# A change to a kernel

A Trainium2 kernel in Tile for eight cores. Each change is traced through the code before it is run; then its result is given, and at the end why.

## The inputs

From the reference program:

~~~python
kernel_name = 'mk_xattn_ffn_d1_seqx_r4_360664'
~~~

The reference program's inputs, by name, type and shape, before any split over the cores:

~~~text
x: bfloat16 [4, 512, 512]
ctx_1024: bfloat16 [4, 512, 256]
L0_xattn_Wq: bfloat16 [512, 512]
L0_xattn_bq: bfloat16 [512]
L0_xattn_Wk: bfloat16 [256, 512]
L0_xattn_bk: bfloat16 [512]
L0_xattn_Wv: bfloat16 [256, 512]
L0_xattn_bv: bfloat16 [512]
L0_xattn_Wkv_dca: bfloat16 [256, 1024]
L0_xattn_bkv_dca: bfloat16 [1024]
L0_xattn_qn_w: bfloat16 [32]
L0_xattn_qn_b: bfloat16 [32]
L0_xattn_kn_w: bfloat16 [32]
L0_xattn_kn_b: bfloat16 [32]
L0_xattn_kn_dca_w: bfloat16 [32]
L0_xattn_kn_dca_b: bfloat16 [32]
L0_xattn_Wo: bfloat16 [512, 512]
L0_xattn_bo: bfloat16 [512]
L0_ffn_Wr: bfloat16 [512, 7]
L0_ffn_br: bfloat16 [7]
L0_ffn_gate_bias: bfloat16 [7]
L0_ffn_Wup: bfloat16 [7, 512, 512]
L0_ffn_bup: bfloat16 [7, 512]
L0_ffn_Wgate: bfloat16 [7, 512, 512]
L0_ffn_bgate: bfloat16 [7, 512]
L0_ffn_Wdown: bfloat16 [7, 512, 512]
L0_ffn_bdown: bfloat16 [7, 512]
L0_ffn_Wsu: bfloat16 [512, 512]
L0_ffn_bsu: bfloat16 [512]
L0_ffn_Wsg: bfloat16 [512, 512]
L0_ffn_bsg: bfloat16 [512]
L0_ffn_Wsd: bfloat16 [512, 512]
L0_ffn_bsd: bfloat16 [512]
~~~

## The kernel

This version passes the check below. Parts that the changes do not touch are left out, as marked.

~~~python
import contextlib
import numpy as np
import ml_dtypes
import concourse.bass as bass
from concourse.libnrt import PhysicalAddress, TRN2_NUM_CORES_PER_NODE, get_dma_mask_from_physical, logical_to_physical_core_id
import concourse.tile as tile
from concourse import mybir
BF = mybir.dt.bfloat16
F32 = mybir.dt.float32
# ... lines 10 to 16 stand in the diff
        "ctx_1024": (("core_a", "core_b"), None, None),
    }
def _consts():
    p = np.arange(128)
    t = np.zeros((128, C_END), np.float32)
    t[:, C_ID:C_ID + 128] = np.eye(128)
    same = (p[:, None] // 32) == (p[None, :] // 32)
    t[:, C_CEN:C_CEN + 128] = np.eye(128) - same / 32.0
# ... lines 25 to 46 stand in the diff
                                         "bdown", "Wsu", "bsu", "Wsg", "bsg", "Wsd", "bsd")}
    with (
        tc.sbuf_pool(name="wts", bufs=1) as wp,
        tc.sbuf_pool(name="acts", bufs=1) as ap,
        tc.sbuf_pool(name="work", bufs=3) as kp,
        tc.psum_pool(name="ps", bufs=1) as pp,
    ):
        pre = tc.sbuf_pool(name="pre", bufs=1)
        pq = pre.__enter__()
        def big(dt=F32):
            return pp.tile([128, 2, 512], dt, name="big", tag="big", bufs=2)
        def one(shape=(128, 512), dt=F32):
            return pp.tile(list(shape), dt, name="one", tag="one", bufs=4)
        ubuf = [ap.tile([128, 4, 128], BF, name=f"ub{i}") for i in range(2)]
        sbuf = [ap.tile([128, 4, 128], BF, name=f"sb{i}") for i in range(2)]
        wz = ap.tile([128, 512], BF, name="wz")
        nc.vector.memset(wz[:], 0.0)
        wps = one()
        for _ in range(10):
            nc.tensor.matmul(wps[:], wz[:, 0:128], wz[:], start=True, stop=True)
        x_sb = ap.tile([128, 2, 512], BF, name="x_sb")
        y_sb = pq.tile([128, 4, 256], BF, name="y_sb")
        cst = wp.tile([128, C_EARLY], BF, name="cst")
        cst2 = wp.tile([128, C_END - C_EARLY], BF, name="cst2")
        wkv = wp.tile([128, 2, 1024], BF, name="wkv")
# ... lines 72 to 78 stand in the diff
        bd = wp.tile([8, 512], BF, name="bd")
        bo_row = wp.tile([1, 512], BF, name="bo_row")
        wr = wp.tile([128, 4, 16], BF, name="wr")
        rbr = wp.tile([2, 16], BF, name="rbr")
        kt = lambda a: a.rearrange("(k p) d -> p k d", p=128)
        bk_v = W["bk"].rearrange("(g hh two d) -> two g hh d", g=2, hh=4, two=2)
        bv_v = W["bv"].rearrange("(g hh two d) -> two g hh d", g=2, hh=4, two=2)
        nc.vector.memset(wr[:], 0.0)
        nc.vector.memset(rbr[:], 0.0)
        nc.vector.memset(rbr[0:1, 15:16], -3.0e38)
        big_loads = []
        def load(eng, out_ap, in_ap, behind=3):
            d = eng.dma_start(out=out_ap, in_=in_ap)
            if len(big_loads) >= behind:
                dep(tc, d, big_loads[-behind], True)
            big_loads.append(d)
        load(nc.sync, x_sb[:], x_rows(ins["x"]), 9)
        load(nc.scalar, cst[:], cst_d[:, 0:C_EARLY], 9)
        load(nc.sync, y_sb[:], kt(ins["ctx_1024"][0]), 9)
        for i in range(2):
            nc.gpsimd.dma_start(out=rows[4 + 2 * i:6 + 2 * i, :].rearrange("g (hh d) -> g hh d", hh=4),
                                in_=(bk_v, bv_v)[i][0])
# ... lines 101 to 115 stand in the diff
            nc.gpsimd.dma_start(out=rows2[2 * i:2 * i + 2, :].rearrange("g (hh d) -> g hh d", hh=4), in_=v[1])
        nc.gpsimd.dma_start(out=rows2[4:8, :], in_=W["bkv_dca"][512:1024].rearrange("(g p) -> g p", p=128))
        nc.gpsimd.dma_start(out=bo_row[:], in_=W["bo"].unsqueeze(0))
        nc.gpsimd.dma_start(out=wr[:, :, 0:7], in_=F["Wr"].rearrange("(k p) e -> p k e", p=128))
        for o, b in ((0, "br"), (8, "br")):
            nc.gpsimd.dma_start(out=rbr[0:1, o:o + 7], in_=F[b].unsqueeze(0))
        nc.gpsimd.dma_start(out=rbr[1:2, 8:15], in_=F["gate_bias"].unsqueeze(0))
        nc.gpsimd.dma_start(out=frows[0:28, :], in_=F["bup"].rearrange("e (g p) -> (e g) p", p=128))
        nc.gpsimd.dma_start(out=frows[28:32, :], in_=F["bsu"].rearrange("(g p) -> g p", p=128))
# ... lines 125 to 127 left out
        nc.gpsimd.dma_start(out=bd[7:8, :], in_=F["bsd"].unsqueeze(0))
        wall = [wp.tile([128, 8, 4, 512], BF, name=f"wall{j}") for j in range(3)]
        wu, wg, wdn = [[w[:, (e + 7) % 8] for e in range(8)] for w in wall]
        names = [("Wsu", "Wsg", "Wsd", 7)] + [("Wup", "Wgate", "Wdown", e) for e in range(7)]
        for cols in ((0, 1), (2,)):
            for nms in names:
                e = nms[3]
                for j in cols:
                    load(nc.sync, wall[j][:, e], kt(F[nms[j]] if e == 7 else F[nms[j]][e]))
        ident = cst[:, C_ID:C_ID + 128]
        cen = cst[:, C_CEN:C_CEN + 128]
# ... lines 139 to 159 stand in the diff
            nc.vector.bn_aggr(out=out2[:, 0:2], in_=st[:])
            nc.scalar.activation(out=out2[:, 2:3], in_=out2[:, 1:2], func=AF.Ln, bias=eps_ap)
            return nc.scalar.activation(out=out2[:, 3:4], in_=out2[:, 2:3], func=AF.Exp, scale=-0.5)
        yt = pq.tile([128, 2, 512], BF, name="yt")
        xnt = pq.tile([128, 4, 256], BF, name="xnt")
        s4s = []
        for t in range(2):
            s4 = kp.tile([128, 4], F32, name="s4")
            ln_stats(x_sb[:, t, :], eps[:, 0:1], s4)
            s4s.append(s4)
        for k in range(2):
            ps = one((128, 512), BF)
            for t in range(4):
                nc.tensor.transpose(ps[:, t * 128:(t + 1) * 128], y_sb[:, t, k * 128:(k + 1) * 128], ident)
            (nc.vector.tensor_copy if k else nc.scalar.copy)(out=yt[:, k, :], in_=ps[:])
        for t in range(2):
            s4 = s4s[t]
            xn = kp.tile([128, 512], BF, name="xn")
            ap_ins = nc.vector.tensor_scalar(out=xn[:], in0=x_sb[:, t, :], scalar1=s4[:, 0:1], scalar2=s4[:, 3:4],
                                             op0=OP.subtract, op1=OP.mult)
            ps = one((128, 4, 128), BF)
            for k in range(4):
                nc.tensor.transpose(ps[:, k, :], xn[:, k * 128:(k + 1) * 128], ident)
            nc.vector.tensor_copy(out=xnt[:, :, t * 128:(t + 1) * 128], in_=ps[:])
        rt = wp.tile([128, 12], F32, name="rt")
        ps = one((128, 12), BF)
        nc.tensor.transpose(ps[:], rows[:], ident[0:12, 0:12])
        nc.vector.tensor_copy(out=rt[:], in_=ps[:])
        bk_m = [rt[:, 4 + g:5 + g] for g in range(4)]
        wkv_h = wkv[:].rearrange("p k (h two d) -> p k h two d", two=2, d=32)
# ... lines 190 to 309 stand in the diff
        mask = ap.tile([128, 2, 8], BF, name="mask")
# ... lines 311 to 317 stand in the diff
            s = big()
            pt = kp.tile([128, 2, 512], BF, name="pt")
# ... lines 320 to 363 stand in the diff
            pa = pas[t]
            s4 = kp.tile([128, 4], F32, name="s4")
            ln_stats(pa[:], eps[:, 0:1], s4)
            for half in range(2):
                hs = slice(half * 256, (half + 1) * 256)
# ... lines 369 to 374 stand in the diff
            nc.vector.tensor_copy(out=xt2[:, :, t * 128:(t + 1) * 128], in_=ps[:])
        lok = ap.tile([128, 1], BF, name="lok")
# ... lines 377 to 389 stand in the diff
            pcs = pgc[:, 16:40].rearrange("p (a e) -> p a e", a=3)
            nc.tensor.matmul(pg, ones[0:2, :], rbr[:], start=True, stop=False)
            for k in range(4):
                nc.tensor.matmul(pg, xt2[:, k, t * 128:(t + 1) * 128], wr[:, k, :], start=False, stop=(k == 3))
            gt = kp.tile([128, 16], F32, name="gt")
            m8 = kp.tile([128, 8], F32, name="m8")
            mk = kp.tile([128, 8], F32, name="mk")
            zz = kp.tile([128, 8], F32, name="zz")
            sm = kp.tile([128, 3], F32, name="sm")
            nc.vector.tensor_copy(out=gt[:], in_=pg)
            nc.vector.max(out=m8[:], in_=gt[:, 8:16])
            nc.vector.tensor_scalar(out=mask[:, t, :], in0=gt[:, 8:16], scalar1=m8[:, 1:2], scalar2=None, op0=OP.is_ge)
            if t == 0:
                nc.tensor.matmul(pcs[:, 0, :], tri, mask[:, 0, :], start=True, stop=True)
            else:
                nc.tensor.matmul(pcs[:, 1, :], ones, mask[:, 0, :], start=True, stop=False)
                nc.tensor.matmul(pcs[:, 1, :], tri, mask[:, 1, :], start=False, stop=True)
                nc.tensor.matmul(pcs[:, 2, 7:8], ones, lok[:], start=True, stop=True)
                nc.tensor.matmul(pcs[:, 2, 0:7], ones, mask[:, 0, 0:7], start=True, stop=False)
                nc.tensor.matmul(pcs[:, 2, 0:7], ones, mask[:, 1, 0:7], start=False, stop=True)
            nc.vector.tensor_tensor(out=posm[:, t, :], in0=pcs[:, t, :], in1=mask[:, t, :], op=OP.mult)
            if t == 1:
                nc.vector.tensor_scalar(out=cnt[:, 0:7], in0=pcs[:, 2, 0:7], scalar1=1.0, scalar2=128.0, op0=OP.max,
                                        op1=OP.min)
                okc = kp.tile([128, 1], F32, name="okc")
                nc.vector.reduce_max(out=okc[:], in_=pcs[:, 2, 0:7], axis=AX.X)
                last_cnt[0] = nc.vector.scalar_tensor_tensor(out=cnt[:, 7:8], in0=okc[:], scalar=128.0, in1=pcs[:, 2, 7:8],
                                               op0=OP.is_le, op1=OP.mult)
            nc.vector.tensor_scalar(out=mk[:], in0=gt[:, 8:16], scalar1=m8[:, 1:2], scalar2=1.0, op0=OP.is_ge,
                                    op1=OP.subtract)
            nc.vector.scalar_tensor_tensor(out=zz[:], in0=mk[:], scalar=1e30, in1=gt[:, 0:8], op0=OP.mult, op1=OP.add)
            nc.vector.reduce_max(out=sm[:, 2:3], in_=zz[:], axis=AX.X, negate=True)
            ex = nc.scalar.activation(out=zz[:], in_=zz[:], func=AF.Exp, bias=sm[:, 2:3], accum_out=sm[:, 0:1])
            nc.vector.reciprocal(out=sm[:, 1:2], in_=sm[:, 0:1])
            nc.vector.tensor_scalar(out=prob[:, t, 0:7], in0=zz[:, 0:7], scalar1=sm[:, 1:2], scalar2=None, op0=OP.mult)
            nc.gpsimd.tensor_copy(out=pb[:, t, 0:7], in_=prob[:, t, 0:7])
            return ex
        def router_t(t):
            ps = one((8, 128), BF)
            nc.tensor.transpose(ps[:], pb[:, t, :], ident)
# ... lines 430 to 433 left out
        def up0(t):
            pu = one((128, 4, 128))
# ... lines 436 to 439 left out
            with tc.issue_after(last_cnt[0].ins) if t else contextlib.nullcontext():
                nc.vector.tensor_tensor(out=us[:, t], in0=pu[:],
                                        in1=frt[:, 28:32].unsqueeze(2).to_broadcast([128, 4, 128]), op=OP.add)
        def gate0(t, past=False):
            sl = kp.tile([128, 4, 128], BF, name="sl0")
            ph = one((128, 4, 128))
            for i in range(4):
                for k in range(4):
                    nc.tensor.matmul(ph[:, i, :], wg[0][:, k, i * 128:(i + 1) * 128], us[:, t, k, :],
                                     start=(k == 0), stop=(k == 3))
            with tc.issue_after(last_exp.ins) if not past else contextlib.nullcontext():
                for i in range(4):
                    nc.scalar.activation(out=sl[:, i, :], in_=ph[:, i, :], func=AF.Silu, bias=frt[:, 60 + i:61 + i])
            return nc.gpsimd.tensor_mul(out=gs[:, :, t * 128:(t + 1) * 128], in0=sl[:], in1=us[:, t])
        frt = wp.tile([128, 64], F32, name="frt")
        def biases():
# ... lines 456 to 502 stand in the diff
                            mybir.EngineType.Pool, mybir.EngineType.SP], min_val=0,
            max_val=128, skip_runtime_bounds_check_because="clamped to 1..128, or to 0..128, when it is written")
        *ns, fast = ns
        regs_of = {}
        for eng, name in ((nc.tensor, "pe"), (nc.vector, "dve"), (nc.scalar, "act")):
            regs = [eng.shape_register(i) for i in range(7)]
            shapes = [[(1, n)] for n in ns]
            if name == "act":
                regs += [eng.shape_register(7 + i) for i in range(7)]
                shapes += [[(1, n), (128, 4)] for n in ns]
            for i in range(0, len(regs), 4):
                eng.move_shape(regs[i:i + 4], shapes[i:i + 4])
            regs_of[name] = regs
        def sized(name, e, f, aps, kw):
            r = regs_of[name][e - 1]
            return f(**{k: a.shape_from_register(r) for k, a in aps.items()}, **kw)
        def exact_attention(xp):
            parts = ((0, 496), (496, 512))
            tm = xp.tile([128, 2, 512], BF, name="xtm")
# ... lines 522 to 529 stand in the diff
                    in1=cst[:, bass.ds(hh + C_B, 1)].unsqueeze(2).to_broadcast([128, 1, 128]), op=OP.mult)
                s = one()
                nc.tensor.matmul(s[:], qm[:], kT[:, bass.ds(g, 1), :], start=True, stop=True)
                mx = xp.tile([128, 2], F32, name="xmx")
                nl = xp.tile([128, 2], F32, name="xnl")
                p = xp.tile([128, 512], BF, name="xp")
                sc = 32 * float(32 ** -0.5)
                for j, (lo, hi) in enumerate(parts):
                    nc.vector.reduce_max(out=mx[:, j:j + 1], in_=s[:, lo:hi], axis=AX.X)
                nc.vector.tensor_scalar(out=mx[:], in0=mx[:], scalar1=-sc, scalar2=None, op0=OP.mult)
                for j, (lo, hi) in enumerate(parts):
                    nc.scalar.activation(out=p[:, lo:hi], in_=s[:, lo:hi], func=AF.Exp, scale=sc,
                                         bias=mx[:, j:j + 1], accum_out=nl[:, j:j + 1])
                nc.vector.reciprocal(out=nl[:], in_=nl[:])
                for j, (lo, hi) in enumerate(parts):
                    nc.vector.tensor_scalar(out=p[:, lo:hi], in0=p[:, lo:hi], scalar1=nl[:, j:j + 1], scalar2=None,
                                            op0=OP.mult)
                ps = one((128, 4, 128), BF)
                for kt in range(4):
                    nc.tensor.transpose(ps[:, kt, :], p[:, kt * 128:(kt + 1) * 128], ident)
                pT = xp.tile([128, 4, 128], BF, name="xpT")
                nc.vector.tensor_copy(out=pT[:], in_=ps[:])
                po = one((128, 32))
                for j, v in enumerate(vh):
                    nc.tensor.matmul(po[:], pT[:, min(j, 3), :], v, start=(j == 0), stop=(j == 4))
                nc.vector.tensor_copy(out=tm[:].rearrange("p t d -> p (t d)")[:, bass.ds(i * 32, 32)], in_=po[:])
            for t in range(2):
                pc = one((128, 4, 128))
                for g in range(4):
                    nc.tensor.matmul(pc[:, g, :], tm[:, t, g * 128:(g + 1) * 128], ident, start=True, stop=True)
                nc.vector.tensor_tensor(out=ctxt[:, t], in0=pc[:],
                                        in1=bvt[:].unsqueeze(2).to_broadcast([128, 4, 128]), op=OP.add)
                residual(t)
                for g in range(4):
                    project(t, g)
        def exact_ffn(xp):
            for t in range(2):
                acc = one()
                nc.tensor.matmul(acc[:], probT[:, t * 128:(t + 1) * 128], bd[:], start=True, stop=True)
                nc.vector.tensor_tensor(out=x1[:, t, :], in0=acc[:], in1=x1[:, t, :], op=OP.add)
            with tc.For_i(0, 8) as e:
# ... lines 571 to 573 left out
                for w, src, dst, col in ((wall[0], xt2, u, 0), (wall[1], u, h, 32)):
                    ph = big()
                    pv = ph[:].rearrange("p a (b n) -> p (a b) n", b=2)
                    for i in range(4):
                        for k in range(4):
                            nc.tensor.matmul(pv[:, i, :], w[:, bass.ds(e, 1), k, i * 128:(i + 1) * 128], src[:, k, :],
                                             start=(k == 0), stop=(k == 3))
                    nc.vector.tensor_tensor(out=dst[:], in0=pv, in1=frt[:, bass.ds(col + 4 * e, 4)].unsqueeze(
                        2).to_broadcast([128, 4, 256]), op=OP.add)
                nc.scalar.activation(out=s[:], in_=h[:], func=AF.Silu)
                nc.vector.tensor_mul(out=s[:], in0=s[:], in1=u[:])
                for t in range(2):
                    acc = one()
                    for k in range(4):
                        nc.tensor.matmul(acc[:], s[:, k, t * 128:(t + 1) * 128], wall[2][:, bass.ds(e, 1), k, :],
                                         start=(k == 0), stop=(k == 3))
                    nc.vector.scalar_tensor_tensor(out=x1[:, t, :], in0=acc[:], scalar=prob[:, t, bass.ds(e, 1)],
                                                   in1=x1[:, t, :], op0=OP.mult, op1=OP.add)
            for a in (posm, prob, pb, probT, us, gs):
                nc.vector.memset(a[:], 0.0)
        up0(1)
        pre.__exit__(None, None, None)
        with tc.If(fast < 128, name="exact"):
            with tc.sbuf_pool(name="exact", bufs=1) as xp:
# ... lines 598 to 603 stand in the diff
                exact_ffn(xp)
        junk = wp.tile([1, 1], F32, name="junk")
        to_silu = nc.scalar.activation(out=junk[:], in_=posm[0:1, 0, 0:1], func=AF.Silu)
        ffn = tc.sbuf_pool(name="ffn", bufs=2, reuse_waits="tile")
        fp = ffn.__enter__()
        selTs, gTs, sels = {}, {}, {}
        xbuf = [fp.tile([128, 4, 128], BF, name=f"xb{i}", bufs=1) for i in range(2)]
        pss = fp.tile([128, 8], F32, name="pss", bufs=1)
        def gather(e):
            sel = fp.tile([128, 2, 128], BF, name=f"sel{e}", bufs=1)
            for t in range(2):
                nc.vector.tensor_scalar(out=sel[:, t, :], in0=iota, scalar1=posm[:, t, e - 1:e], scalar2=None,
                                        op0=OP.is_equal)
            px = one((128, 4, 128))
# ... lines 618 to 626 left out
        def back(e):
            sel = sels[e]
            px = big()
            for t in range(2):
                nc.tensor.matmul(px[:, 0, t * 128:(t + 1) * 128], sel[:, t, :], ident, start=True, stop=True)
            for t in range(2):
                nc.tensor.matmul(px[:, 0, 256:257], sel[:, t, :], pb[:, t, e - 1:e], start=(t == 0), stop=(t == 1))
            selT = fp.tile([128, 2, 128], BF, name=f"selT{e}", bufs=1)
            nc.scalar.copy(out=selT[:].rearrange("p t n -> p (t n)"), in_=px[:, 0, 0:256])
            nc.vector.tensor_copy(out=pss[:, e:e + 1], in_=px[:, 0, 256:257])
            selTs[e] = selT
        def up(e):
            col = 4 * (e - 1)
            pu = one((128, 4, 128))
# ... lines 641 to 644 left out
            for i in range(4):
                sized("dve", e, nc.vector.tensor_scalar, dict(out=ubuf[e % 2][:, i, :], in0=pu[:, i, :]),
                      dict(scalar1=frt[:, col + i:col + i + 1], scalar2=None, op0=OP.add))
        def gate(e):
            col = 32 + 4 * (e - 1)
            ph = one((128, 4, 128))
# ... lines 651 to 654 left out
            if True:
                for i in range(4):
                    sized("act", e, nc.scalar.activation, dict(out=sbuf[e % 2][:, i, :], in_=ph[:, i, :]),
                          dict(func=AF.Silu, bias=frt[:, col + i:col + i + 1]))
            gT = fp.tile([128, 4, 128], BF, name=f"gT{e}", bufs=1)
# ... lines 660 to 675 left out
        mine = [ap.tile(s, BF, name=f"mine{i}") for i, s in enumerate(shapes)]
        every = [fp.tile([128, 7, s[1] * 256], BF, name=f"every{i}", bufs=1) for i, s in enumerate(shapes)]
# ... lines 678 to 680 left out
        def base(acc, t, c, first):
            cs = slice(c * 256, (c + 1) * 256)
            ts = slice(t * 128, (t + 1) * 128)
            nc.tensor.matmul(acc, probT[:, ts], bd[:, cs], start=first, stop=False, skip_group_check=True)
            for k in range(4):
                nc.tensor.matmul(acc, gs[:, k, ts], wdn[0][:, k, cs], start=False, stop=False, skip_group_check=True)
        def down(e0, c):
            es = [e for e in (e0, e0 + 1) if e < 8]
            pe = big()
            for i, e in enumerate(es):
# ... lines 691 to 693 left out
            eo = fp.tile([128, 512], BF, name="eo", bufs=4)
            for i, e in enumerate(es):
                dst, src = eo[:, i * 256:(i + 1) * 256], pe[:, 0, i * 256:(i + 1) * 256]
                if i == 0:
                    nc.scalar.mul(out=dst, in_=src, mul=pss[:, e:e + 1])
                else:
                    nc.vector.tensor_scalar(out=dst, in0=src, scalar1=pss[:, e:e + 1], scalar2=None, op0=OP.mult)
            return [(e, eo[:, i * 256:(i + 1) * 256]) for i, e in enumerate(es)]
        def scatter(acc, t, eos):
            for e, eo in eos:
                nc.tensor.matmul(acc, selTs[e][:, t, :], eo, start=False, stop=(e == 7), skip_group_check=True)
        acc = one((128, 2, 256))
# ... lines 706 to 714 left out
        accs = [one((128, 256)) for _ in range(2)]
# ... lines 716 to 718 left out
        nc.vector.tensor_tensor(out=mine[0][:], in0=acc[:], in1=x1[:, :, 0:256], op=OP.add)
# ... lines 720 to 723 left out
        for t in range(2):
            scatter(accs[t][:], t, eos)
            nc.vector.tensor_tensor(out=mine[1 + t][:, 0, :], in0=accs[t][:], in1=x1[:, t, 256:512], op=OP.add)
# ... lines 727 to 739 left out
        for i, (ts, cs) in enumerate(((slice(0, 2), slice(0, 256)), (slice(0, 1), slice(256, 512)),
                                      (slice(1, 2), slice(256, 512)))):
# ... lines 742 to 755 left out
def _ap(h):
    return h[tuple(slice(None) for _ in h.shape)]
~~~

## The check

Each version is built for the chip and then run in the instruction-level simulator with its race detector on. The run must end, and the outputs must be finite and agree with the reference within bounds. A version can fail by a data race, a semaphore race, a deadlock, NaN or inf, wrong values, a read of memory that it has not written, or a refusal by the build. The simulator fills memory that was never written with NaN and refuses most reads of bytes that still belong to an earlier tile. Tile gives a tile its slot at its first write; tiles of one tag take their slots in the order in which the code first writes them, while other ready work may be reordered; a deadlock over slots is found when the kernel is built. The race detector takes semaphore waits and drains, with what follows from them, as order. Queue order serves between TensorE's matmuls and transposes, except in the row-tile case below; on another engine it does not order a compute instruction's write after an earlier compute instruction's read, whatever the distance. It also counts as data races, when nothing orders them, two engines on one PSUM bank and 32-partition quadrant, reads included; two matmuls from different row tiles of one tiling mode into one bank and quadrant; and two Pool instructions in which different Q7 cores both read or both write the same 16 partitions, the cores being counted from each operand's start partition. A wait on an engine's compute instruction covers its earlier compute instructions. Most reads of SBUF or PSUM bytes last written under another tensor's name are refused, padding included.

## Change 1, to the kernel above

~~~diff
--- before.py
+++ after.py
@@ -10,7 +10,7 @@
 AF = mybir.ActivationFunctionType
 OP = mybir.AluOpType
 AX = mybir.AxisListType
-C_ID, C_CEN, C_B, C_MASK, C_EARLY, C_TRI, C_ONE, C_IOTA, C_END = 0, 128, 256, 272, 274, 274, 402, 530, 658
+C_ID, C_CEN, C_B, C_EARLY, C_MASK, C_TRI, C_ONE, C_IOTA, C_END = 0, 128, 256, 260, 260, 324, 452, 580, 708
 def input_shard_spec():
     return {
         "x": (("core_a", "core_b"), "hbm", None),
@@ -25,22 +25,15 @@
     t[:, C_TRI:C_TRI + 128] = p[:, None] <= p[None, :]
     t[:, C_ONE:C_ONE + 128] = 1.0
     t[:, C_IOTA:C_IOTA + 128] = p[None, :] + 1
-    for g in range(2):
-        for h in range(8):
-            t[:, C_B + g * 8 + h] = ((p // 32 + 4 * g) == h) / 32.0
-    t[:, C_MASK] = p < 112
-    t[:, C_MASK + 1] = p >= 112
-    e = np.zeros((8, 256), np.float32)
-    for g in range(2):
-        for m in range(128):
-            e[4 * g + m // 32, g * 128 + m] = 1.0
-    return t.astype(ml_dtypes.bfloat16), e.astype(ml_dtypes.bfloat16)
+    for h in range(4):
+        t[:, C_B + h] = (p // 32 == h) / 32.0
+    t[:, C_MASK:C_MASK + 32] = (p < 112)[:, None]
+    t[:, C_MASK + 32:C_MASK + 64] = (p >= 112)[:, None]
+    return t.astype(ml_dtypes.bfloat16)
 def kernel(tc, ins, outs):
     nc = tc.nc
     out = outs[0]
-    cst_np, exp_np = _consts()
-    cst_d = nc.inline_tensor(cst_np, name="cst_tab")
-    exp_d = nc.inline_tensor(exp_np, name="exp_tab")
+    cst_d = nc.inline_tensor(_consts(), name="cst_tab")
     W = {k: _ap(ins["L0_xattn_" + k]) for k in ("Wq", "bq", "Wk", "bk", "Wv", "bv", "Wkv_dca", "bkv_dca",
                                           "qn_w", "qn_b", "kn_w", "kn_dca_w", "Wo", "bo")}
     F = {k: _ap(ins["L0_ffn_" + k]) for k in ("Wr", "br", "gate_bias", "Wup", "bup", "Wgate", "bgate", "Wdown",
@@ -72,7 +65,6 @@
         wd = wp.tile([128, 2, 1024], BF, name="wd")
         wq = wp.tile([128, 4, 512], BF, name="wq")
         wo = wp.tile([128, 4, 512], BF, name="wo")
-        etab = pq.tile([8, 256], BF, name="etab")
         rows = wp.tile([12, 128], BF, name="rows")
         rows2 = wp.tile([12, 128], BF, name="rows2")
         frows = wp.tile([64, 128], BF, name="frows")
@@ -101,15 +93,15 @@
         nc.gpsimd.dma_start(out=rows[8:12, :], in_=W["bkv_dca"][0:512].rearrange("(g p) -> g p", p=128))
         nc.gpsimd.dma_start(out=rows[0:4, :], in_=W["bq"].rearrange("(g p) -> g p", p=128))
         load(nc.scalar, wkv[:, :, 0:512], kt(W["Wk"]), 9)
-        load(nc.sync, wq[:], kt(W["Wq"]), 9)
+        load(nc.sync, wq[:, :, 0:256], kt(W["Wq"][:, 0:256]), 9)
         load(nc.scalar, wd[:, :, 0:512], kt(W["Wkv_dca"][:, 0:512]), 9)
         nc.scalar.preload_act_table_set("natural_log_exp_and_others")
-        load(nc.sync, wkv[:, :, 512:1024], kt(W["Wv"]), 4)
-        nc.gpsimd.dma_start(out=etab[:], in_=exp_d[:, :])
         for i, b in ((8, "qn_b"), (9, "kn_w"), (10, "kn_dca_w"), (11, "qn_w")):
             nc.gpsimd.dma_start(out=rows2[i:i + 1, :].rearrange("a (r d) -> a r d", r=4),
                                 in_=W[b].unsqueeze(0).unsqueeze(0).to_broadcast([1, 4, 32]))
-        load(nc.sync, wd[:, :, 512:1024], kt(W["Wkv_dca"][:, 512:1024]), 4)
+        load(nc.sync, wkv[:, :, 512:1024], kt(W["Wv"]), 9)
+        load(nc.sync, wd[:, :, 512:1024], kt(W["Wkv_dca"][:, 512:1024]), 5)
+        load(nc.sync, wq[:, :, 256:512], kt(W["Wq"][:, 256:512]), 4)
         load(nc.sync, cst2[:], cst_d[:, C_EARLY:C_END], 4)
         load(nc.sync, wo[:], kt(W["Wo"]), 4)
         for i, v in enumerate((bk_v, bv_v)):
@@ -139,21 +131,16 @@
         tri = cst2[:, C_TRI - C_EARLY:C_TRI - C_EARLY + 128]
         ones = cst2[:, C_ONE - C_EARLY:C_ONE - C_EARLY + 128]
         iota = cst2[:, C_IOTA - C_EARLY:C_IOTA - C_EARLY + 128]
-        cmask = cst[:, C_MASK:C_MASK + 2]
+        cmask = cst2[:, C_MASK - C_EARLY:C_MASK - C_EARLY + 64].rearrange("p (m c) -> p m c", m=2)
         eps = wp.tile([128, 2], F32, name="eps")
         nc.vector.memset(eps[:, 0:1], 1e-5)
         nc.vector.memset(eps[:, 1:2], 1e-6)
-        ym3 = pq.tile([128, 2, 128], BF, name="ym3")
-        yd3 = pq.tile([128, 2, 128], BF, name="yd3")
-        nc.vector.memset(ym3[:], 0.0)
-        nc.vector.memset(yd3[:], 0.0)
         prob = ap.tile([128, 2, 8], F32, name="prob")
         pb = ap.tile([128, 2, 8], BF, name="pb")
         nc.vector.memset(prob[:], 1.0)
         nc.vector.memset(pb[:], 1.0)
-        v012 = ap.tile([128, 3, 16, 33], BF, name="v012")
-        v3 = ap.tile([128, 16, 66], BF, name="v3")
-        nc.vector.memset(v012[:, :, :, 32:33], 1.0)
+        v012 = ap.tile([128, 3, 16, 32], BF, name="v012")
+        v3 = ap.tile([128, 2, 16, 32], BF, name="v3")
         def ln_stats(src, eps_ap, out2):
             st = kp.tile([128, 6], F32, name="st")
             nc.vector.bn_stats(out=st[:], in_=src)
@@ -190,120 +177,115 @@
         wk = pq.tile([128, 2, 512], BF, name="wk")
         with tc.issue_after(ap_ins.ins):
             for half in range(2):
-                nc.vector.tensor_copy(
+                (nc.gpsimd if half else nc.vector).tensor_copy(
                     out=wk[:, :, half * 256:(half + 1) * 256].rearrange("p k (h d) -> p k h d", d=32),
                     in_=wkv_h[:, :, half * 8:(half + 1) * 8, 0, :])
-        rawk = pq.tile([128, 4, 512], BF, name="rawk")
-        rawq = pq.tile([128, 4, 256], BF, name="rawq")
-        ck = pq.tile([128, 4, 512], BF, name="ck")
-        cq = pq.tile([128, 4, 256], BF, name="cq")
-        sqk = pq.tile([128, 4, 512], BF, name="sqk")
-        sqq = pq.tile([128, 4, 256], BF, name="sqq")
+        raw = pq.tile([128, 4, 768], BF, name="raw")
+        ckq = pq.tile([128, 4, 768], BF, name="ckq")
+        sq = pq.tile([128, 4, 768], BF, name="sq")
         kT = ap.tile([128, 4, 512], BF, name="kT")
         qT = ap.tile([128, 4, 256], BF, name="qT")
-        nc.vector.tensor_copy(out=ym3[:, :, 0:112], in_=yt[:, :, 384:496])
-        nc.vector.tensor_copy(out=yd3[:, :, 112:128], in_=yt[:, :, 496:512])
-        nc.vector.tensor_copy(out=v3[:, :, 32:33], in_=cmask[:, 0:1].unsqueeze(1).to_broadcast([128, 16, 1]))
-        nc.vector.tensor_copy(out=v3[:, :, 65:66], in_=cmask[:, 1:2].unsqueeze(1).to_broadcast([128, 16, 1]))
         def raw_k(g, act):
-            sl = slice(g * 128, (g + 1) * 128)
             ps = one()
             for k in range(2):
-                nc.tensor.matmul(ps[:, 0:496], wk[:, k, sl], yt[:, k, 0:496], start=(k == 0), stop=(k == 1))
+                nc.tensor.matmul(ps[:, 0:496], wk[:, k, g * 128:(g + 1) * 128], yt[:, k, 0:496], start=(k == 0),
+                                 stop=(k == 1))
             if act:
-                nc.scalar.activation(out=rawk[:, g, 0:496], in_=ps[:, 0:496], func=AF.Identity, bias=bk_m[g])
+                nc.scalar.activation(out=raw[:, g, 0:496], in_=ps[:, 0:496], func=AF.Identity, bias=bk_m[g])
             else:
-                nc.vector.tensor_scalar(out=rawk[:, g, 0:496], in0=ps[:, 0:496], scalar1=bk_m[g], scalar2=None,
+                nc.vector.tensor_scalar(out=raw[:, g, 0:496], in0=ps[:, 0:496], scalar1=bk_m[g], scalar2=None,
                                         op0=OP.add)
-        def raw_q(half):
-            ps = one((128, 2, 256))
-            for i in range(2):
-                g = 2 * half + i
-                for k in range(4):
-                    nc.tensor.matmul(ps[:, i, :], wq[:, k, g * 128:(g + 1) * 128], xnt[:, k, :], start=(k == 0),
-                                     stop=(k == 3))
-            nc.vector.tensor_tensor(out=rawq[:, 2 * half:2 * half + 2, :], in0=ps[:],
-                                    in1=rt[:, 2 * half:2 * half + 2].unsqueeze(2).to_broadcast([128, 2, 256]),
-                                    op=OP.add)
+        def raw_q(g):
+            ps = one((128, 256))
+            for k in range(4):
+                nc.tensor.matmul(ps[:], wq[:, k, g * 128:(g + 1) * 128], xnt[:, k, :], start=(k == 0), stop=(k == 3))
+            nc.vector.tensor_scalar(out=raw[:, g, 512:768], in0=ps[:], scalar1=rt[:, g:g + 1], scalar2=None,
+                                    op0=OP.add)
         def raw_dca():
             ps = one((128, 4, 16))
             for g in range(4):
                 for k in range(2):
                     nc.tensor.matmul(ps[:, g, :], wd[:, k, g * 128:(g + 1) * 128], yt[:, k, 496:512],
                                      start=(k == 0), stop=(k == 1))
-            nc.vector.tensor_tensor(out=rawk[:, :, 496:512], in0=ps[:],
+            nc.vector.tensor_tensor(out=raw[:, :, 496:512], in0=ps[:],
                                     in1=rt[:, 8:12].unsqueeze(2).to_broadcast([128, 4, 16]), op=OP.add)
-        def center_k(half):
-            hs = slice(2 * half, 2 * half + 2)
-            psc = big()
-            for i in range(2):
-                nc.tensor.matmul(psc[:, i, :], cen, rawk[:, 2 * half + i, :], start=True, stop=True)
-            nc.scalar.copy(out=ck[:, hs, :], in_=psc[:])
-            (nc.gpsimd if half else nc.vector).tensor_mul(out=sqk[:, hs, :], in0=ck[:, hs, :], in1=ck[:, hs, :])
-        def center_q(half):
-            hs = slice(2 * half, 2 * half + 2)
-            psc = one((128, 2, 256))
-            nc.tensor.matmul(psc[:], cen, rawq[:, hs, :], start=True, stop=True)
-            nc.scalar.copy(out=cq[:, hs, :], in_=psc[:])
-            (nc.gpsimd if half else nc.vector).tensor_mul(out=sqq[:, hs, :], in0=cq[:, hs, :], in1=cq[:, hs, :])
-        lnv = pq.tile([8, 768], F32, name="lnv")
-        rstd = [pq.tile([8, 768], BF, name=f"rstd{i}") for i in range(2)]
-        def inv_std(half):
-            for lo, hi, sq in ((0, 512, sqk), (512, 768, sqq)):
-                st = one((128, hi - lo))
-                for i in range(2):
-                    nc.tensor.matmul(st[0:8, :], cst[:, C_B + 8 * i:C_B + 8 * i + 8], sq[:, 2 * half + i, :],
-                                     start=(i == 0), stop=(i == 1))
-                nc.scalar.activation(out=lnv[:, lo:hi], in_=st[0:8, :], func=AF.Ln, bias=eps[0:8, 1:2])
-                nc.scalar.activation(out=rstd[half][:, lo:hi], in_=lnv[:, lo:hi], func=AF.Exp, scale=-0.5)
+        def two_parts(early):
+            if early:
+                b = big()
+                return b, b[:, 0, :], b[:, 1, 0:256]
+            return None, one()[:], one((128, 256))[:]
+        def center(g, early):
+            b, pk, pv = two_parts(early)
+            nc.tensor.matmul(pk, cen, raw[:, g, 0:512], start=True, stop=True)
+            nc.tensor.matmul(pv, cen, raw[:, g, 512:768], start=True, stop=True)
+            if early:
+                nc.scalar.copy(out=ckq[:, g, :], in_=b[:].rearrange("p a n -> p (a n)")[:, 0:768])
+            else:
+                nc.scalar.copy(out=ckq[:, g, 0:512], in_=pk)
+                nc.vector.tensor_copy(out=ckq[:, g, 512:768], in_=pv)
+            (nc.vector if early else nc.gpsimd).tensor_mul(out=sq[:, g, :], in0=ckq[:, g, :], in1=ckq[:, g, :])
+        rstd = [pq.tile([128, 6, 128], BF, name=f"rstd{g}") for g in range(4)]
+        def inv_std(g, early):
+            st = one((128, 6, 4))
+            for i in range(6):
+                nc.tensor.matmul(st[:, i, :], sq[:, g, i * 128:(i + 1) * 128], cst[:, C_B:C_B + 4], start=True,
+                                 stop=True)
+            lnv = kp.tile([128, 6, 4], F32, name="lnv")
+            nc.scalar.activation(out=lnv[:], in_=st[:], func=AF.Ln, bias=eps[:, 1:2])
+            r = kp.tile([128, 6, 4], BF, name="r")
+            nc.scalar.activation(out=r[:], in_=lnv[:], func=AF.Exp, scale=-0.5)
+            (nc.vector if early else nc.gpsimd).tensor_copy(
+                out=rstd[g][:].rearrange("p i (h d) -> p (i h) d", h=4),
+                in_=r[:].rearrange("p i h -> p (i h)").unsqueeze(2).to_broadcast([128, 24, 32]))
         rt2 = wp.tile([128, 12], F32, name="rt2")
         bvt = wp.tile([128, 4], F32, name="bvt")
+        cmf = wp.tile([128, 2], F32, name="cmf")
         def vectors2():
             ps = one((128, 12), BF)
             nc.tensor.transpose(ps[:], rows2[:], ident[0:12, 0:12])
             nc.vector.tensor_copy(out=rt2[:], in_=ps[:])
             nc.gpsimd.tensor_add(out=bvt[:], in0=rt2[:, 0:4], in1=rt2[:, 4:8])
             nc.gpsimd.tensor_copy(out=wr[:, :, 8:15], in_=wr[:, :, 0:7])
-        def expand(g):
-            et = etab[:, (g % 2) * 128:(g % 2) * 128 + 128]
-            r = rstd[g // 2]
-            ps = one()
-            nc.tensor.matmul(ps[:], et, r[:, 0:512], start=True, stop=True)
+            nc.gpsimd.tensor_copy(out=cmf[:], in_=cmask[:, :, 0])
+        def expand(g, early):
+            _, pk, pv = two_parts(early)
+            for i in range(6):
+                dst = pk[:, i * 128:(i + 1) * 128] if i < 4 else pv[:, (i - 4) * 128:(i - 3) * 128]
+                nc.tensor.matmul(dst, rstd[g][:, i, :], ident, start=True,
+                                 stop=True)
+            nc.vector.scalar_tensor_tensor(out=qT[:, g, :], in0=pv, scalar=rt2[:, 11:12], in1=ckq[:, g, 512:768],
+                                           op0=OP.mult, op1=OP.mult)
             for lo, hi, w in ((0, 496, 9), (496, 512, 10)):
-                nc.vector.scalar_tensor_tensor(out=kT[:, g, lo:hi], in0=ps[:, lo:hi], scalar=rt2[:, w:w + 1],
-                                               in1=ck[:, g, lo:hi], op0=OP.mult, op1=OP.mult)
-            ps = one((128, 256))
-            nc.tensor.matmul(ps[:], et, r[:, 512:768], start=True, stop=True)
-            nc.vector.scalar_tensor_tensor(out=qT[:, g, :], in0=ps[:], scalar=rt2[:, 11:12], in1=cq[:, g, :],
-                                           op0=OP.mult, op1=OP.mult)
+                nc.vector.scalar_tensor_tensor(out=kT[:, g, lo:hi], in0=pk[:, lo:hi], scalar=rt2[:, w:w + 1],
+                                               in1=ckq[:, g, lo:hi], op0=OP.mult, op1=OP.mult)
             nc.vector.tensor_scalar(out=qT[:, g, :], in0=qT[:, g, :], scalar1=rt2[:, 8:9], scalar2=None, op0=OP.add)
-        def value(t):
-            ps = one()
+        def value(t, half, act):
+            ps = one((128, 8, 32))
+            hs = slice(8 * half, 8 * half + 8)
             for k in range(2):
-                if t < 4:
-                    lhs = yt[:, k, t * 128:(t + 1) * 128] if t < 3 else ym3[:, k, :]
-                    nc.tensor.matmul(ps[:], lhs, wkv_h[:, k, :, 1, :], start=(k == 0), stop=(k == 1))
-                else:
-                    nc.tensor.matmul(ps[:], yd3[:, k, :], wd[:, k, 512:1024], start=(k == 0), stop=(k == 1))
-            dst = v012[:, t, :, 0:32] if t < 3 else (v3[:, :, 0:32] if t == 3 else v3[:, :, 33:65])
-            src = ps[:].rearrange("p (h d) -> p h d", d=32)
-            (nc.vector.tensor_copy if t < 3 else nc.scalar.copy)(out=dst, in_=src)
+                rhs = wkv_h[:, k, hs, 1, :] if t < 4 else wd[:, k, 512 + 256 * half:768 + 256 * half]
+                nc.tensor.matmul(ps[:], yt[:, k, min(t, 3) * 128:min(t, 3) * 128 + 128], rhs, start=(k == 0),
+                                 stop=(k == 1))
+            if t < 3:
+                (nc.scalar.copy if act else nc.vector.tensor_copy)(out=v012[:, t, hs, :], in_=ps[:])
+            elif act:
+                nc.scalar.mul(out=v3[:, t - 3, hs, :], in_=ps[:], mul=cmf[:, t - 3:t - 2])
+            else:
+                nc.vector.tensor_scalar(out=v3[:, t - 3, hs, :], in0=ps[:], scalar1=cmf[:, t - 3:t - 2], scalar2=None,
+                                        op0=OP.mult)
         raw_k(0, True)
-        raw_k(1, True)
         raw_q(0)
         raw_dca()
-        center_k(0)
+        center(0, True)
+        raw_k(1, True)
         raw_q(1)
-        center_q(0)
-        raw_k(2, False)
         vectors2()
-        inv_std(0)
-        raw_k(3, False)
-        center_q(1)
-        center_k(1)
-        expand(0)
-        for t in range(5):
-            value(t)
+        inv_std(0, True)
+        center(1, True)
+        for t in range(3):
+            value(t, 0, True)
+        expand(0, True)
+        inv_std(1, True)
         x1 = ap.tile([128, 2, 512], F32, name="x1")
         xn2 = ap.tile([128, 2, 512], BF, name="xn2")
         xt2 = ap.tile([128, 4, 256], BF, name="xt2")
@@ -311,7 +293,8 @@
         probT = ap.tile([8, 256], BF, name="probT")
         posm = ap.tile([128, 2, 8], F32, name="posm")
         cnt = ap.tile([128, 8], mybir.dt.int32, name="cnt")
-        lall = ap.tile([128, 2, 4, 8], F32, name="lall")
+        rlim = ap.tile([128, 256], F32, name="rlim")
+        nc.gpsimd.memset(rlim[:], 0.0)
         ctxt = ap.tile([128, 2, 4, 128], BF, name="ctxt")
         pos, tms, pas = {}, {}, {}
         def scores(t, g, pr):
@@ -320,44 +303,43 @@
             for kt in range(4):
                 for j in range(2):
                     b = 32 * (2 * pr + j)
-                    nc.tensor.matmul(s[:, j, kt * 128:(kt + 1) * 128],
-                                     kT[b:b + 32, g, kt * 128:(kt + 1) * 128],
+                    nc.tensor.matmul(s[:, j, kt * 128:(kt + 1) * 128], kT[b:b + 32, g, kt * 128:(kt + 1) * 128],
                                      qT[b:b + 32, g, t * 128:(t + 1) * 128], start=True, stop=True)
             nc.scalar.activation(out=pt[:], in_=s[:], func=AF.Exp, scale=float(32 ** -0.5))
             return pt
         def weigh(t, g, pr, pt):
             if pr == 0:
-                pos[t, g] = one()
+                pos[t, g] = one((128, 4, 128))
             po = pos[t, g]
-            for j in range(2):
-                hh = 2 * pr + j
-                h = 4 * g + hh
-                nc.tensor.matmul(po[:, 66 * hh:66 * hh + 66], pt[:, j, 384:512], v3[:, h, :], start=True, stop=False)
-                for kt in range(3):
-                    nc.tensor.matmul(po[:, 66 * hh:66 * hh + 33], pt[:, j, kt * 128:(kt + 1) * 128],
-                                     v012[:, kt, h, :], start=False, stop=(kt == 2))
+            for kt in range(4):
+                jobs = [(0, lambda h: v012[:, kt, h, :] if kt < 3 else v3[:, 0, h, :]),
+                        (1, lambda h: ones[:, 0:32] if kt < 3 else cmask[:, 0, :])]
+                if kt == 3:
+                    jobs += [(2, lambda h: v3[:, 1, h, :]), (3, lambda h: cmask[:, 1, :])]
+                for c, lhs in jobs:
+                    for j in range(2):
+                        hh = 2 * pr + j
+                        nc.tensor.matmul(po[32 * hh:32 * hh + 32, c, :], lhs(4 * g + hh),
+                                         pt[:, j, kt * 128:(kt + 1) * 128], start=(kt == 0 and c == 0),
+                                         stop=(kt == 3), skip_group_check=True)
             if pr == 0:
                 return
-            pov = po[:, 0:264].rearrange("p (h m d) -> p h m d", h=4, m=2)
-            rl = kp.tile([128, 4, 2], F32, name="rl")
-            nc.vector.reciprocal(out=rl[:].unsqueeze(3), in_=pov[:, :, :, 32:33])
-            tm = kp.tile([128, 2, 4, 32], BF, name="tm")
-            nc.vector.tensor_tensor(out=tm[:].rearrange("p m h d -> p h m d"), in0=pov[:, :, :, 0:32],
-                                    in1=rl[:].unsqueeze(3).to_broadcast([128, 4, 2, 32]), op=OP.mult)
-            nc.vector.tensor_copy(out=lall[:, t, g, :].rearrange("p (h m) -> p h m", m=2).unsqueeze(3),
-                                  in_=pov[:, :, :, 32:33])
-            tms[t, g] = tm
+            pov = po[:].rearrange("p (m c) q -> p m c q", m=2)
+            rr = kp.tile([128, 2, 128], F32, name="rr", bufs=2)
+            nc.vector.reciprocal(out=rr[:], in_=pov[:, :, 1, :])
+            tm = kp.tile([128, 2, 128], F32, name="tm", bufs=2)
+            nc.vector.tensor_tensor(out=tm[:], in0=pov[:, :, 0, :], in1=rr[:], op=OP.mult)
+            nc.vector.scalar_tensor_tensor(out=ctxt[:, t, g, :], in0=tm[:, 0, :], scalar=bvt[:, g:g + 1],
+                                           in1=tm[:, 1, :], op0=OP.add, op1=OP.add)
+            rf = rr[:].rearrange("p m q -> p (m q)")
+            rc = kp.tile([128, 256], F32, name="rc", bufs=2)
+            nc.gpsimd.tensor_scalar(out=rc[:], in0=rf, scalar1=1e-15, scalar2=1e15, op0=OP.max, op1=OP.min)
+            nc.gpsimd.tensor_tensor(out=rc[:], in0=rf, in1=rc[:], op=OP.subtract)
+            nc.gpsimd.tensor_add(out=rlim[:], in0=rlim[:], in1=rc[:])
         def residual(t):
             pas[t] = one()
             nc.tensor.matmul(pas[t][:], ident, x_sb[:, t, :], start=True, stop=False)
             nc.tensor.matmul(pas[t][:], ones[0:1, :], bo_row[:], start=False, stop=False)
-        def context(t, g):
-            po = pos[t, g]
-            for m in range(2):
-                nc.tensor.matmul(po[:, 264:392], tms[t, g][:, m].rearrange("p h d -> p (h d)"), ident,
-                                 start=(m == 0), stop=(m == 1))
-            nc.vector.tensor_scalar(out=ctxt[:, t, g, :], in0=po[:, 264:392], scalar1=bvt[:, g:g + 1], scalar2=None,
-                                    op0=OP.add)
         def project(t, g):
             nc.tensor.matmul(pas[t][:], ctxt[:, t, g, :], wo[:, g, :], start=False, stop=(g == 3))
         def norm2(t):
@@ -369,6 +351,7 @@
                 nc.vector.tensor_scalar(out=xn2[:, t, hs], in0=pa[:, hs], scalar1=s4[:, 0:1],
                                         scalar2=s4[:, 3:4], op0=OP.subtract, op1=OP.mult)
             nc.scalar.copy(out=x1[:, t, :], in_=pa[:])
+        def norm2_t(t):
             ps = one((128, 4, 128), BF)
             for k in range(4):
                 nc.tensor.transpose(ps[:, k, :], xn2[:, t, k * 128:(k + 1) * 128], ident)
@@ -377,13 +360,9 @@
         for b in ubuf + sbuf:
             nc.gpsimd.memset(b[:], 0.0)
         def in_range():
-            lr = lall[:].rearrange("p t g h -> p (t g h)")
-            ge = kp.tile([128, 64], F32, name="ge")
-            le = kp.tile([128, 64], F32, name="le")
-            nc.gpsimd.tensor_scalar(out=ge[:], in0=lr, scalar1=1e-15, scalar2=None, op0=OP.is_ge)
-            nc.gpsimd.tensor_scalar(out=le[:], in0=lr, scalar1=1e15, scalar2=None, op0=OP.is_le)
-            nc.gpsimd.tensor_mul(out=ge[:], in0=ge[:], in1=le[:])
-            nc.vector.tensor_reduce(out=lok[:], in_=ge[:], axis=AX.X, op=OP.min)
+            lim = kp.tile([128, 1], F32, name="lim")
+            nc.vector.reduce_sum(out=lim[:], in_=rlim[:], axis=AX.X)
+            nc.vector.tensor_scalar(out=lok[:], in0=lim[:], scalar1=0.0, scalar2=None, op0=OP.is_equal)
         def router(t):
             pgc = one((128, 40))
             pg = pgc[:, 0:16]
@@ -456,47 +435,51 @@
             ps = one((128, 64), BF)
             nc.tensor.transpose(ps[:], frows[:], ident[0:64, 0:64])
             nc.vector.tensor_copy(out=frt[:], in_=ps[:])
-        def warm(po):
-            for _ in range(4):
-                nc.tensor.matmul(po[:, 392:512], wz[:, 0:128], wz[:, 0:120], start=False, stop=False,
-                                 skip_group_check=True)
-        groups = [(0, 0), (0, 1), (1, 0), (0, 2), (0, 3), (1, 1), (1, 2), (1, 3)]
-        pairs = [(t, g, pr) for t, g in groups for pr in range(2)]
-        todo = {i: [] for i in range(-1, 16)}
+        groups = [(0, 0), (1, 0), (0, 1), (0, 2), (0, 3), (1, 1), (1, 2), (1, 3)]
+        chunks = [(t, g, pr) for t, g in groups for pr in range(2)]
+        todo = {i: [] for i in range(16)}
         def at(i, f, *a):
             todo[i].append(lambda: f(*a))
-        at(-1, expand, 1)
-        at(1, inv_std, 1)
-        at(2, residual, 0)
-        at(3, expand, 2)
-        at(5, expand, 3)
+        at(0, value, 3, 0, True)
+        at(0, value, 4, 0, True)
+        at(0, expand, 1, True)
+        at(0, raw_k, 2, False)
+        at(0, raw_q, 2)
+        at(1, center, 2, False)
+        at(1, raw_k, 3, False)
+        at(1, raw_q, 3)
+        at(2, inv_std, 2, False)
+        at(2, center, 3, False)
+        at(3, expand, 2, False)
+        at(3, inv_std, 3, False)
+        for t in range(5):
+            at(4 if t < 3 else 5, value, t, 1, t % 2 == 0)
+        at(5, expand, 3, False)
         at(6, biases)
-        for m, (t, g) in enumerate(groups[:-1]):
-            at(2 * m + 3, context, t, g)
-            if t == 0:
-                at(2 * m + 3, project, t, g)
+        at(8, residual, 0)
+        for g in range(3):
+            at(9, project, 0, g)
+        at(11, project, 0, 3)
         at(11, norm2, 0)
         at(12, residual, 1)
         at(12, project, 1, 0)
+        at(13, norm2_t, 0)
         at(13, project, 1, 1)
-        at(13, router, 0)
+        at(14, router, 0)
         at(14, up0, 0)
         at(15, project, 1, 2)
         at(15, router_t, 0)
-        pts = {0: scores(*pairs[0])}
-        for i, p in enumerate(pairs):
-            for f in todo[i - 1]:
+        pts = {i: scores(*chunks[i]) for i in range(2)}
+        for i, p in enumerate(chunks):
+            if i + 2 < 16:
+                pts[i + 2] = scores(*chunks[i + 2])
+            weigh(*p, pts.pop(i))
+            for f in todo[i]:
                 f()
-            if i + 1 < len(pairs):
-                pts[i + 1] = scores(*pairs[i + 1])
-            weigh(*p, pts.pop(i))
-            warm(pos[p[0], p[1]])
-        for f in todo[15]:
-            f()
-        context(1, 3)
         project(1, 3)
+        norm2(1)
+        norm2_t(1)
         in_range()
-        norm2(1)
         last_exp = router(1)
         _, ns = nc.values_load_multi_w_load_instructions(
             cnt[0:1, 0:8], [mybir.EngineType.PE, mybir.EngineType.Activation, mybir.EngineType.DVE,
@@ -522,8 +505,8 @@
             with tc.For_i(0, 32) as i:
                 t, h = i // 16, i % 16
                 g, hh = h // 4, h % 4
-                vh = [v012[:, kt, bass.ds(h, 1), 0:32] for kt in range(3)]
-                vh += [v3[:, bass.ds(h, 1), lo:lo + 32] for lo in (0, 33)]
+                vh = [v012[:, kt, bass.ds(h, 1), :] for kt in range(3)]
+                vh += [v3[:, m, bass.ds(h, 1), :] for m in range(2)]
                 qm = xp.tile([128, 128], BF, name="xqm")
                 nc.vector.tensor_tensor(
                     out=qm[:].unsqueeze(1), in0=qT[:, bass.ds(g, 1), bass.ds(t * 128, 128)],
@@ -598,6 +581,7 @@
                 exact_attention(xp)
                 for t in range(2):
                     norm2(t)
+                    norm2_t(t)
                 for t in range(2):
                     last_exp = router(t)
                     router_t(t)
~~~

### Trace

1. Hunks in order.
- Constants: `C_B` is now 4 columns wide. `C_MASK` moves to 260 (= `C_EARLY`), 64 wide, in `cst2`. `C_END` is 708. `exp_d` is gone.
- Loads: `etab` is gone, `wq` is loaded in two halves, and queue distances change.
- Setup: `ym3`, `yd3` and the ones columns are dropped. `v012` is [128,3,16,32] and `v3` is [128,2,16,32].
- Normalisation: `raw`, `ckq`, `sq`, `rstd[g]`, `lnv`, `r`, `cmf`; PSUM tags `one` and `big`.
- `value(t, half, act)` writes `v012` and `v3`.
- `weigh` has transposed output in a `one` bank, plus `rr`, `tm`, `rc`, `rlim`. `context` and `lall` are gone.
- `norm2_t` is split off. `in_range` uses `rlim`.
- Schedule: new `groups`, `chunks`, `todo`; scores run two ahead; `warm` is removed.
- Exact path: `vh` indices, `norm2_t`.

2. Constants. `cst2` holds 708 - 260 = 448 columns: mask 0..63, tri 64..191, ones 192..319, iota 320..447. The load `cst_d[:, C_EARLY:C_END]` fills all of them. `exact_attention` reads column `hh + C_B` with hh 0..3, and `_consts` writes `(p // 32 == h) / 32.0` for h 0..3. Closed.

3. Centring and `inv_std`. Is each operand shaped correctly? `sq[:, g, i*128:...]` is stationary [128 channels, 128 positions] and the moving operand has 4 columns, so `st[:, i, :]` is [128,4]. There are six outputs, each with `start=True` and none accumulating later, so the clearing of bits by the next start loses no data. `rstd[g]` broadcasts 24 groups of 32, which is 768 values. `expand` multiplies by `ident` and so transposes back to [channel, position]; i = 0..3 fill `pk` and i = 4, 5 fill `pv`. The numbers agree.

4. Engines on one bank in the late `center`: ScalarE reads `pk` and VectorE reads `pv`. These are two `one` tiles, hence two banks. In the early form only ScalarE reads the `big` tile. GpSimd's operands here are `ckq`, `sq`, `r` and `rstd`, all SBUF and all starting at partition 0. No collision.

5. `weigh` bits. For hh = 0, the c=0, kt=0 matmul has `start=True` on partitions 0..31. By the Trainium skill's page on PSUM, this clears the bank's written bits in that quadrant only. Then c=1, kt=0 with start False finds clear bits and overwrites. At kt=3, c=2 and c=3 overwrite likewise. hh = 1, 2 and 3 each have their own quadrant and their own start. `pr = 1` starts quadrants 2 and 3 without touching 0 and 1. The contraction is 128 rows, so there are no differing row tiles. `(m c)` gives c=0,1 as numerator and denominator of mask 0, and c=2,3 of mask 1. Correct.

6. `scores`: j selects the row tile 32*(2*pr+j) and also the bank `s[:, j, ...]`, so two row tiles never share a bank within one tile. The next use of a slot waits for the Exp that read it. `pt` has `bufs=3`, and trip i holds chunks i, i+1 and i+2, which is three. Fits.

7. Order of first writes against reads in the loop. The body is:
`pts[i + 2] = scores(*chunks[i + 2])`, then `weigh(*p, pts.pop(i))`, then `for f in todo[i]: f()`.
- Keys: `expand(1)` runs in todo 0, and the first scores with g=1 is chunk 4, emitted at i=2. `expand(2)` runs in todo 3, and chunk 6 is emitted at i=4. `expand(3)` runs in todo 5, and chunk 8 is emitted at i=6. All in time.
- Values, heads 8 and up: chunk 6 is weighed at i=6, and half 1 is written in todo 4 and 5. In time.
- Values, heads 0..7: before the loop, `for t in range(3): value(t, 0, True)` writes `v012` only.

8. Who writes `v3` before the weigh of trip 0? Chunk 0 is (0, 0, 0), so h = 0 and 1. At kt=3 its jobs read `v3[:, 0, h, :]` for c=0 and `v3[:, 1, h, :]` for c=2. The only writers of `v3` are the two t >= 3 branches of `value`. The first calls to them are `at(0, value, 3, 0, True)` and `at(0, value, 4, 0, True)`, and `todo[0]` runs after `weigh(*p, pts.pop(0))`. The old setup copies into `v3` are removed and no memset takes their place. Four matmuls (two heads, two masks) therefore read `v3` bytes that nothing earlier in the code wrote.

9. Could reordering rescue it? Dependencies follow the traced order. The read comes first in the code, so the later `value(3, ...)` write to the same bytes becomes a write after a read and waits for the matmuls, not the other way round. The tile also has no slot yet, since its first write lies behind. On every schedule the matmul finds no written `v3`; at best the memory there is NaN fill or an earlier tile's bytes. A cyclic wait on the slot inside the builder is conceivable, but the printed lines do not show one. This suspicion stays open as a failure.

10. Remaining places. Values t=3 and t=4 both use `yt` positions 384..511. The masks `cmf[:, 0:1]` and `cmf[:, 1:2]` are written in `vectors2` before any `value` call. Correct apart from the timing.
`in_range`: `rlim` is set to zero on GpSimd, and each `rc` is an exact zero when the clamp leaves `rr` alone, so `lim` is 0 and `lok` is 1. `tm` and `rr` are fp32 SBUF.
`ctxt` adds `bvt` per partition, and partitions are now channels 32*hh+d, matching `wo[:, g, :]`.

11. Slots of `one` (4). The late `center` takes two while at most one `po` is open. From trip 8 to trip 11 `pas[0]` and one `po` are open, leaving two. `pas[1]` opens at 12, after `norm2(0)` at 11. Tight but served. `project(0, 3)` at 11 follows chunk 9, and `project(1, 2)` at 15 follows chunk 13. These hold.

12. Exact path: `vh` has three `v012` entries and two `v3` entries, with `pT[:, min(j, 3), :]` pairing j=3 and j=4 with the same last position block. That is correct under the masks.

13. Weighing. The arithmetic and the PSUM bits of the new layout hold. The one fault is the position of the todo list after `weigh` in trip 0: `v3` is read before its first write, on every schedule. The forecast is a failure by a read of memory never written. NaN in the sums is the next way it could be reported, and a refusal or cycle at build over the missing slot comes behind that.

Verdict before the run: it reads memory that it has not written, or goes out of bounds (chance of passing: 4 in 100).

### Result

The version read memory that it had not written, or went out of bounds.

~~~text
concourse.bass_interp.WorkerFailure: Worker process crashed during simulation: 1 (exit code 1), 2 (exit code 1), 3 (exit code 1), 4 (exit code 1), 5 (exit code 1), 6 (exit code 1), 7 (exit code 1), 8 (exit code 1)
Worker 1 raised RuntimeError: Attempt to read data for sbuf tensor v3_213 (id: 33) accessed memory that's uninitialized
(The other workers' errors are in this exception's `raised`, and on stderr.)
~~~

## Trying a fix

Step 8 found this fault: the uninitialized `v3_213` is `v3`, which the weigh of chunk 0 reads before `todo[0]` runs `value(3, 0, True)` and `value(4, 0, True)`. Both calls must precede the loop, where `yt`, `wd` and `cmf` are already written in code order.

~~~diff
--- before.py
+++ after.py
@@ -283,5 +283,5 @@
         inv_std(0, True)
         center(1, True)
-        for t in range(3):
+        for t in range(5):
             value(t, 0, True)
         expand(0, True)
@@ -441,6 +441,4 @@
         def at(i, f, *a):
             todo[i].append(lambda: f(*a))
-        at(0, value, 3, 0, True)
-        at(0, value, 4, 0, True)
         at(0, expand, 1, True)
         at(0, raw_k, 2, False)
~~~

Heads 0..7 of both masks of `v3` are now written before chunk 0 is weighed, and half 1 still comes in trips 4 and 5, before chunk 6. The two added `one` tiles are each emptied by ScalarE while no `po` is open, so no slot cycle appears, and SBUF totals stay. What remains is a second fault in the later schedule or left-out lines that the early crash hid. Chance of passing: 86 in 100.

The patched version passed the check.

The run confirms that writing both masks of `v3` for heads 0 to 7 before the loop cures the fault, in the simulator; the patched version was not run on a chip. It adds no order beyond moving two calls, and gives up their place behind the weigh of chunk 0. They now precede `expand(0, True)` too. Between `scores(*chunks[i + 2])` and `weigh` in trip 0 would be another place by the code, untested; so the calls need only precede the weigh of chunk 0, not the loop as the text before the patch says.

## Why change 1 failed

The rule that decides is that a matmul's read of memory never written is refused; it comes from the stated check. The kernel before the change was protected by `for t in range(5): value(t)` ahead of the loop, which filled the value columns of `v3`, plus the two copies of `cmask` into its mask columns. By the code, a chip would multiply leftover SBUF bytes into the sums of chunk 0, so it would be harmed too (not run).

The trace in hindsight. The forecast was right, and step 8 decided it. The result settles the doubt of step 9: the build finished without a cycle over the slot, and the simulator met uninitialized memory and not an earlier tile's bytes. The passing run of the patched version is consistent in the simulator with steps 5, 6 and 11, on the PSUM bits, the three `pt` buffers and the four `one` slots, since the patch moves only two calls; it tests none of these steps alone.

To carry over. When work is moved into a per-trip todo list, check whether the list runs before or after that trip's reader, and list every writer of each tile that trip 0 reads, above all when old initialising copies are removed in the same change.
